# A change to a kernel

A Trainium2 kernel in raw Bass. Each change is traced through the code before it is run; then its result is given, and at the end why.

## The inputs

From the reference program:

~~~python
kernel_name = 'mk_sandwich_d1_jaxref_r4_2899e7'
_drawn_inputs = setup_inputs
def setup_inputs(seed: int=0):
    np.random.seed(seed)
    _w = jnp.asarray
    def _L0_attn_setup():
        import jax, jax.numpy as jnp
        import numpy as np
        B, S, DIM, HD = (64, 200, 256, 128)
        BASE = 10000.0
        def _rope(t, cos, sin):
            tr = t[..., 0::2]
            ti = t[..., 1::2]
            rr = tr * cos - ti * sin
            ri = tr * sin + ti * cos
            return jnp.stack([rr, ri], axis=-1).reshape(t.shape)
        key = jax.random.key(seed)
        ks = jax.random.split(key, 5)
        x = jax.random.normal(ks[0], (B, S, DIM), jnp.float32)
        si = DIM ** (-0.5)
        so = HD ** (-0.5)
        wq = jax.random.normal(ks[1], (HD, DIM), jnp.float32) * si
        wk = jax.random.normal(ks[2], (HD, DIM), jnp.float32) * si
        wv = jax.random.normal(ks[3], (HD, DIM), jnp.float32) * si
        wo = jax.random.normal(ks[4], (DIM, HD), jnp.float32) * so
        return {'x': x, 'wq': wq, 'wk': wk, 'wv': wv, 'wo': wo}
    _L0_attn_in = _L0_attn_setup()
    def _L0_ffn_setup():
        import jax, jax.numpy as jnp
        import numpy as np
        EPS = 1e-09
        RMS_EPS = 1e-06
        TOP_K = 2
        LOOPS = 2
        def _rmsnorm(x, w):
            var = jnp.mean(x * x, axis=-1, keepdims=True)
            return x * jax.lax.rsqrt(var + RMS_EPS) * w
        def _swiglu(x, w1, w3, w2):
            h = jax.nn.silu(x @ w1) * (x @ w3)
            return h @ w2
        key = jax.random.key(seed)
        ks = jax.random.split(key, 5)
        B, S, D, F, E = (4, 512, 256, 512, 8)
        z = jax.random.normal(ks[0], (B, S, D), dtype=jnp.float32)
        norm_w = jnp.ones((D,), dtype=jnp.float32)
        router_w = jax.random.normal(ks[1], (D, E), dtype=jnp.float32) * 0.02
        w1 = jax.random.normal(ks[2], (E, D, F), dtype=jnp.float32) * 0.02
        w3 = jax.random.normal(ks[3], (E, D, F), dtype=jnp.float32) * 0.02
        w2 = jax.random.normal(ks[4], (E, F, D), dtype=jnp.float32) * 0.02
        return {'z': z, 'norm_w': norm_w, 'router_w': router_w, 'w1': w1, 'w3': w3, 'w2': w2}
    _L0_ffn_in = _L0_ffn_setup()
    _d = {'L0_attn_x': _L0_attn_in['x'], 'L0_attn_wq': _L0_attn_in['wq'], 'L0_attn_wk': _L0_attn_in['wk'], 'L0_attn_wv': _L0_attn_in['wv'], 'L0_attn_wo': _L0_attn_in['wo'], 'L0_ffn_norm_w': _L0_ffn_in['norm_w'], 'L0_ffn_router_w': _L0_ffn_in['router_w'], 'L0_ffn_w1': _L0_ffn_in['w1'], 'L0_ffn_w3': _L0_ffn_in['w3'], 'L0_ffn_w2': _L0_ffn_in['w2']}
    _x0 = _d['L0_attn_x']
    _d['L0_attn_x'] = jax.random.normal(jax.random.fold_in(jax.random.key(seed), 1), (2, 2048, 256), dtype=_x0.dtype)
    del _x0
    return _d
def setup_inputs(seed=0):
    import zlib
    import numpy as np
    out = dict(_drawn_inputs(seed))
    spreads = {'L0_ffn_norm_w': (1.0, 0.6)}
    factors = {'L0_ffn_router_w': 4.253, 'L0_ffn_w1': 3.705, 'L0_ffn_w3': 3.655, 'L0_ffn_w2': 3.656}
    for name, (base, spread) in spreads.items():
        noise = np.random.default_rng([zlib.crc32(name.encode()), seed]).standard_normal(out[name].shape)
        drawn = base * np.exp(spread * noise) if base else spread * noise
        out[name] = jnp.asarray(drawn.astype(out[name].dtype))
    for name, factor in factors.items():
        out[name] = (out[name] * factor).astype(out[name].dtype)
    return out
~~~

## The kernel

This version passes the check below. Parts that the changes do not touch are left out, as marked.

~~~python
from contextlib import ExitStack
import concourse.bass as bass
import numpy as np
from concourse import mybir
ALU = mybir.AluOpType
ACT = mybir.ActivationFunctionType
AX = mybir.AxisListType
F32 = mybir.dt.float32
F16 = mybir.dt.float16
I32 = mybir.dt.int32
U32 = mybir.dt.uint32
ABSMAX = bass.bass_isa.ReduceOp.absmax
P = 128
B, S, D, HD = 2, 2048, 256, 128
NE, FF, LOOPS = 8, 512, 2
DC, FC = D // P, FF // P
NT = S // P
PAIRS = NT // 2
KB = S // 512
TILES = 2 * S // P + NE - 1
ROWS = TILES * P
UNROLL = 3
# ... lines 23 to 35 stand in the diff
    inv = np.float32(1.0) / np.float32(ROPE_BASE) ** (np.arange(0, HD, 2, dtype=np.float32) / np.float32(HD))
    ang = np.arange(S - 1, dtype=np.float32)[:, None] * inv[None, :]
    cos = np.concatenate([np.ones((1, HD // 2), np.float32), np.cos(ang)])
    sin = np.concatenate([np.zeros((1, HD // 2), np.float32), np.sin(ang)])
    return (np.stack([cos, sin, cos], axis=1) * np.float32(QKV_SCALE)).astype(np.float32)
def sandwich_kernel(nc, x, wq, wk, wv, wo, norm_w, router_w, w1, w3, w2, rope, out, sorted_rows, expert_rows):
    with ExitStack() as ctx:
        def sb(name, shape, dt=F32):
# ... lines 44 to 51 stand in the diff
        ones = sb("ones", [P, P])
        neg_half = sb("neg_half", [P, NT])
        norm_c = sb("norm_c", [P, DC])
        router_c = sb("router_c", [P, DC, NE])
# ... lines 56 to 66 stand in the diff
        silu_scale = sb("silu_scale", [P, 1])
        gate_scale = sb("gate_scale", [P, 1])
        y_unscale = sb("y_unscale", [P, 1])
        arena = sb("arena", [P, ARENA])
        used = [0]
        def take(words):
            a = arena[:, used[0] : used[0] + words]
            used[0] += words
            assert used[0] <= ARENA, used[0]
            return a
# ... lines 77 to 80 left out
        pT = take(2 * S // 2).bitcast(F16).rearrange("p (l s) -> p l s", l=2)
        tab = take(NT * 3 * HD // 2)
        rot = take(2 * 2 * 2 * HD).rearrange("p (u m n) -> p u m n", u=2, m=2)
        qk_tok = take(2 * 2 * HD).rearrange("p (u n) -> p u n", u=2)
        xn = take(2 * D).rearrange("p (u d) -> p u d", u=2)
        xT = take(2 * 2 * D // 2).bitcast(F16).rearrange("p (l u c t) -> p l u c t", l=2, u=2, c=DC)
        o_tok = take(HD)
# ... lines 88 to 95 stand in the diff
        stats = take(NT * 6).rearrange("p (t k) -> p t k", t=NT)
        mean_x = take(NT)
        rstd_x = take(NT)
        tmp_x = take(4 * NT).rearrange("p (k t) -> p k t", k=4)
# ... lines 100 to 102 left out
        row_rec = take(1)
# ... lines 104 to 107 left out
        y_rstd = take(1)
        y_shift = take(1)
        psum_s = ctx.enter_context(nc.psum_tensor("psum_s", [P, S], F32))
        psum_t = [ctx.enter_context(nc.psum_tensor(f"psum_t{i}", [P, 512], F32)) for i in range(2)]
        psum_o = ctx.enter_context(nc.psum_tensor("psum_o", [P, 512], F32))
        psum_y = ctx.enter_context(nc.psum_tensor("psum_y", [P, 512], F32))
        s_x = [sem(f"x_loaded{i}") for i in range(4)]
        s_attn_w = sem("attn_weights_loaded")
        s_small = sem("small_inputs_loaded")
        s_tab = sem("rope_loaded")
        s_raw = [sem(f"expert_loaded{e}") for e in range(NE)]
        s_zero_fill = sem("sorted_rows_zeroed")
# ... lines 120 to 124 left out
        s_wt_hi = sem("attn_weights_hi")
        s_wt_lo = sem("attn_weights_lo")
# ... lines 127 to 133 stand in the diff
        s_xn = sem("xn_ready")
        s_tx = sem("xn_turned")
# ... lines 136 to 138 left out
        s_v_hi = sem("v_hi")
# ... lines 140 to 151 left out
        s_pv = sem("weighted_values_ready")
        s_sum = sem("row_sum_ready")
        s_rec = sem("row_rec_ready")
        s_o_part = sem("o_part_ready")
        s_o = sem("o_ready")
        s_to = sem("o_turned")
# ... lines 158 to 163 left out
        s_yvar = sem("y_var_ready")
        s_yrstd = sem("y_rstd_ready")
# ... lines 166 to 171 stand in the diff
        block_stack = ctx.enter_context(ExitStack())
        block = block_stack.enter_context(nc.Block())
        @block.sync
        def _(sp):
# ... lines 176 to 194 stand in the diff
                    n = chunks * width
                    sp.dma_start(w_raw[:, at : at + n].rearrange("p (c f) -> p c f", c=chunks),
                                 w[e].rearrange("(c p) f -> p c f", p=P)).then_inc(s_raw[e], 16)
                    at += n
            sp.wait_ge(s_const, 3)
            for h in range(B):
# ... lines 201 to 207 stand in the diff
            nc.gpsimd.memset(ones[:, :], 1.0).then_inc(s_const, 1)
            nc.gpsimd.memset(zeros, 0.0).then_inc(s_const, 1)
# ... lines 210 to 213 left out
            nc.gpsimd.affine_select(out=before[:, :], in_=ones[:, :], compare_op=ALU.is_gt, fill=0.0,
                                    base=0, pattern=[[1, P]], channel_multiplier=-1).then_inc(s_const, 1)
# ... lines 216 to 238 stand in the diff
                    if not (isinstance(n, int) and n == 0):
                        pool.wait_ge(s_tqk, n)
                    c = rot[:, u, 0, :].rearrange("p (m c k) -> p m c k", m=2, c=2)
                    s = rot[:, u, 1, :].rearrange("p (m c k) -> p m c k", m=2, c=2)
# ... lines 243 to 269 stand in the diff
            act.wait_ge(s_wt, 2)
            for m in range(3):
                src = psum_t[m // 2][:, (m % 2) * D : (m % 2 + 1) * D].rearrange("p (c n) -> p c n", c=DC)
                nc.scalar.activation(wqkvT[:, :, 0, m * HD : (m + 1) * HD], src, ACT.Copy,
                                     scale=scale_a[:, m : m + 1]).then_inc(s_wt_hi, 1)
            nc.scalar.activation(woT[:, 0, :], psum_t[1][:, D : 2 * D], ACT.Copy,
                                 scale=scale_a[:, 3:4]).then_inc(s_wt_hi, 1)
            def x_hi(n):
                act.wait_ge(s_tx, n + 1)
                nc.scalar.activation(xT[:, 0, :, :, :].rearrange("p u c t -> p (u c t)"), psum_t[0][:, :],
                                     ACT.Copy).then_inc(s_xt_hi, 1)
            def v_hi(n, i):
                for u in range(2):
                    act.wait_ge(s_qkv, 2 * n + u + 1)
                    nc.scalar.activation(v_sb[:, bass.ds((2 * i + u) * 2 * HD, HD)],
                                         psum_s[:, u * 512 + 2 * HD : u * 512 + 3 * HD], ACT.Copy,
                                         scale=QKV_SCALE).then_inc(s_v_hi, 1)
            def qk_hi(n, i):
                act.wait_ge(s_tqk, n + 1)
                nc.scalar.activation(qkT[:, 0, :, bass.ds(i * 2 * P, 2 * P)],
                                     psum_t[1][:, :].rearrange("p (m t) -> p m t", m=2), ACT.Copy).then_inc(s_qk_hi, 1)
            def p_hi(t, g):
# ... lines 292 to 304 stand in the diff
                if new:
                    act.wait_ge(s_negmax, t + 1)
                    for h in range(2):
                        if turn:
                            act.wait_ge(s_tp, 4 * (t - 1) + 2 * h + 2)
# ... lines 310 to 339 stand in the diff
                dve_steps[0] += 1
                ins.then_inc(s_dve, 1)
                dve.wait_ge(s_dve, dve_steps[0])
            def powers(amax, pow2, scale, signal):
                link(nc.vector.tensor_scalar(amax, amax, 2.0**-60, None, ALU.max))
# ... lines 345 to 352 stand in the diff
            link(nc.vector.tensor_scalar(alpha[:, :], alpha[:, :], 2.0 ** (-2 * (W_EXP - 4)) / float(np.sqrt(HD)), None, ALU.mult))
            link(nc.vector.tensor_scalar(neg_alpha[:, :], alpha[:, :], -1.0, None, ALU.mult))
            link(nc.vector.tensor_tensor(attn_eps[:, :], scale_a[:, 2:3], scale_a[:, 3:4], ALU.mult))
            link(nc.vector.tensor_scalar(attn_eps[:, :], attn_eps[:, :], X_SCALE * QKV_SCALE, None, ALU.mult))
            link(nc.vector.tensor_tensor(attn_eps[:, :], attn_eps[:, :], attn_eps[:, :], ALU.mult))
            nc.vector.tensor_scalar(attn_eps[:, :], attn_eps[:, :], LN_EPS, None, ALU.mult).then_inc(s_scale_a, 1)
            dve.wait_ge(s_wt_hi, 4)
            for m in range(3):
                src = psum_t[m // 2][:, (m % 2) * D : (m % 2 + 1) * D].rearrange("p (c n) -> p c n", c=DC)
                at = slice(m * HD, (m + 1) * HD)
                nc.vector.scalar_tensor_tensor(wqkvT[:, :, 1, at], src, scale_a[:, m : m + 1], wqkvT[:, :, 0, at],
# ... lines 364 to 395 stand in the diff
                        dve.wait_ge(s_tx, n)
                    nc.vector.tensor_scalar(xn[:, u, :], x_sb[:, tile_of(2 * n + u)], mean_x[:, bass.ds(2 * i + u, 1)],
                                            rstd_x[:, bass.ds(2 * i + u, 1)], ALU.subtract, ALU.mult).then_inc(s_xn, 1)
            def x_lo(n):
                dve.wait_ge(s_xt_hi, n + 1)
                nc.vector.tensor_tensor(xT[:, 1, :, :, :].rearrange("p u c t -> p (u c t)"), psum_t[0][:, :],
                                        xT[:, 0, :, :, :].rearrange("p u c t -> p (u c t)"), ALU.subtract).then_inc(s_xt_lo, 1)
# ... lines 403 to 421 left out
            def qk_lo(n, i):
                dve.wait_ge(s_qk_hi, n + 1)
                at = bass.ds(i * 2 * P, 2 * P)
                nc.vector.tensor_tensor(qkT[:, 1, :, at], psum_t[1][:, :].rearrange("p (m t) -> p m t", m=2),
                                        qkT[:, 0, :, at], ALU.subtract).then_inc(s_qk_lo, 1)
            def p_lo(t, g):
                dve.wait_ge(s_p_hi, 4 * t + g + 1)
                at = slice(g * 512, (g + 1) * 512)
                nc.vector.scalar_tensor_tensor(pT[:, 1, at], psum_t[g % 2][:, :], P_SCALE, pT[:, 0, at],
                                               ALU.mult, ALU.subtract).then_inc(s_p_lo, 1)
            def half_max(t, h):
# ... lines 433 to 449 stand in the diff
                if new:
                    half_max(t, 1)
                    dve.wait_ge(s_max, 2 * t + 2)
                    nc.vector.scalar_tensor_tensor(neg_max, row_max[:, 0:1], row_max[:, 1:2], neg_alpha[:, 0:1],
                                                   ALU.max, ALU.mult).then_inc(s_negmax, 1)
                if turn:
                    p_lo(t - 1, 2)
                    p_lo(t - 1, 3)
                if fin:
                    dve.wait_ge(s_proj, t - 1)
                    nc.vector.bn_stats(y_stats, psum_y[:, D : 2 * D]).then_inc(s_ystat, 1)
                    dve.wait_ge(s_ystat, t - 1)
                    dve.sem_inc(s_held, 1)
                    nc.vector.bn_aggr(y_mv, y_stats).then_inc(s_ymv, 1)
# ... lines 464 to 516 stand in the diff
            pe.wait_ge(s_attn_w, 64)
            for m in range(4):
                for c in range(DC):
                    at = (m % 2) * D + c * P
                    last = nc.tensor.transpose(psum_t[m // 2][:, at : at + P], attn_raw[:, m, c * P : (c + 1) * P], ident[:, :])
                if m % 2:
                    last.then_inc(s_wt, 1)
            def turn_x(n):
# ... lines 525 to 533 left out
                last.then_inc(s_tx, 1)
            def qkv(n):
                pe.wait_ge(s_xt_lo, n + 1)
                for u in range(2):
# ... lines 538 to 542 left out
                    last.then_inc(s_qkv, 1)
            def turn_qk(n):
                if not (isinstance(n, int) and n == 0):
                    pe.wait_ge(s_qk_lo, n)
                for u in range(2):
                    pe.wait_ge(s_qk, 2 * n + u + 1)
                    for m in range(2):
                        last = nc.tensor.transpose(psum_t[1][:, (2 * m + u) * P : (2 * m + u + 1) * P],
                                                   qk_tok[:, u, m * HD : (m + 1) * HD], ident[:, :])
                last.then_inc(s_tqk, 1)
            def turn_p(t, g):
                pe.wait_ge(s_exp, 2 * t + g // 2 + 1)
                for k in range(4):
                    kc = 4 * g + k
                    last = nc.tensor.transpose(psum_t[g % 2][:, k * P : (k + 1) * P], probs[:, kc * P : (kc + 1) * P], ident[:, :])
                last.then_inc(s_tp, 1)
            def scores(i, kb):
                for k, (lq, lk) in enumerate(((0, 0), (0, 1), (1, 0))):
# ... lines 561 to 567 stand in the diff
                            pe.wait_ge(s_p_lo, 4 * t - 6 + g + 1)
                        turn_p(t - 1, g)
                if new:
                    for h in range(2):
                        if turn:
                            pe.wait_ge(s_exp, 2 * t - 1 + h)
                        scores(i, 2 * h)
# ... lines 575 to 581 stand in the diff
                    for g in range(2, 4):
                        pe.wait_ge(s_p_lo, 4 * (t - 1) + g - 1)
                        turn_p(t - 1, g)
                if fin:
                    pe.wait_ge(s_o_lo, t - 1)
                    for k, (lo, lw) in enumerate(((0, 0), (0, 1), (1, 0))):
                        last = nc.tensor.matmul(psum_y[:, D : 2 * D], oT[:, lo, :], woT[:, lw, :], start=(k == 0), stop=(k == 2))
                    last.then_inc(s_proj, 1)
                if turn:
                    if fin:
                        pe.wait_ge(s_o, t - 1)
                    for kc in range(NT):
# ... lines 594 to 596 left out
                        nc.tensor.matmul(psum_o[:, 0 : 2 * HD], pT[:, 0, at], v_sb[:, kc * 2 * HD : (kc + 1) * 2 * HD],
                                         start=(kc == 0), stop=False, skip_group_check=True)
                        last = nc.tensor.matmul(psum_o[:, 0:HD], pT[:, 1, at], v_tiles[:, kc, 0, :],
                                                start=False, stop=(kc == NT - 1), skip_group_check=True)
                    last.then_inc(s_pv, 1)
# ... lines 602 to 625 stand in the diff
        z_rows = z_aug.rearrange("p (t w) -> p t w", w=ZW)
        x_tile = take(UNROLL * ZW).rearrange("p (u w) -> p u w", u=UNROLL)
        x_row = take(D)
        e_xT = take(2 * D // 2).bitcast(F16).rearrange("p (l c t) -> p l c t", l=2, c=DC)
# ... lines 630 to 740 left out
        def _(sp):
            def load(k, i, u):
                s = k * TILES + i * UNROLL + u
                if not (isinstance(s, int) and s < UNROLL):
                    sp.wait_ge(s_xrow, s - UNROLL + 1)
                rows = bass.ds((i * UNROLL + u) * P, P)
                sp.dma_start(x_tile[:, u, :], sorted_rows[order[k][1]][rows, :]).then_inc(s_ldx[u], 16)
            def store(k, i, u):
                sp.wait_ge(s_yrow, k * TILES + i * UNROLL + u + 1)
                rows = bass.ds((i * UNROLL + u) * P, P)
                sp.dma_start(expert_rows[order[k][1]][rows, :], y_row[:, u, :]).then_inc(s_sty[u], 16)
            def all_scattered(k):
                sp.wait_ge(s_scat[order[k][1]], 16 * 2 * NT * (order[k][0] + 1))
# ... lines 754 to 769 left out
            for c in range(2 * B):
                t = c * NT // 2
                sp.wait_ge(s_out_r, t + NT // 2)
                sp.dma_start(out_view[:, t : t + NT // 2, :], src[:, t : t + NT // 2, :]).then_inc(s_out, 16)
# ... lines 774 to 853 left out
                def x_hi(s):
                    act.wait_ge(s_te, s + 1)
                    nc.scalar.activation(e_xT[:, 0, :, :].rearrange("p c t -> p (c t)"), psum_x, ACT.Copy).then_inc(s_ex_hi, 1)
# ... lines 857 to 892 left out
            def link(ins):
                dve_steps[0] += 1
                ins.then_inc(s_dve, 1)
                dve.wait_ge(s_dve, dve_steps[0])
# ... lines 897 to 1245 left out
~~~

## The check

Each version is built for the chip and then run in the instruction-level simulator with its race detector on. The run must end, and the outputs must be finite and agree with the reference within bounds. A version can fail by a data race, a semaphore race, a deadlock, NaN or inf, wrong values, a read of memory that it has not written, or a refusal by the build. The simulator fills memory that was never written with NaN and refuses most reads of bytes that still belong to an earlier tile.

## Change 1, to the kernel above

~~~diff
--- before.py
+++ after.py
@@ -23,13 +23,14 @@
 ZW = D + 4
 GROUP = 512
 NG = (2 * DC * FF + FC * D) // GROUP
+SPLITS = 2
 EW = NG * 2 * GROUP
 LN_EPS, RMS_EPS, GATE_EPS = 1e-5, 1e-6, 1e-9
 W_EXP = 9
 X_SCALE = 2.0**11
 QKV_SCALE = 2.0**-15
 P_SCALE = 2.0**14
-ARENA = 19700
+ARENA = 18670
 EXP_BITS = 0x7F800000
 ROPE_BASE = 10000.0
 def rope_table():
@@ -44,8 +45,10 @@
             return ctx.enter_context(nc.sbuf_tensor(name, shape, dt))
         def sem(name):
             return ctx.enter_context(nc.semaphore(name))
-        w_raw = sb("w_raw", [P, NE * NG * GROUP])
-        w_split = w_raw[:, :].bitcast(F16)
+        w_all = sb("w_all", [P, (NE * NG + SPLITS) * GROUP])
+        w_raw = w_all[:, SPLITS * GROUP :]
+        w_split = w_all[:, :].bitcast(F16)
+        zeros = w_all[:, 0 : 3 * ZW]
         x_sb = sb("x_sb", [P, B * NT * D])
         ident = sb("ident", [P, P])
         before = sb("before", [P, P])
@@ -56,11 +59,11 @@
         amax_a = sb("amax_a", [P, 4])
         pow_a = sb("pow_a", [P, 4])
         scale_a = sb("scale_a", [P, 4])
-        amax_g = sb("amax_g", [P, NE, NG])
+        amax_g = sb("amax_g", [P, NE * NG])
         amax_f = sb("amax_f", [P, 8])
         pow_f = sb("pow_f", [P, 3])
         scale_f = sb("scale_f", [P, 3])
-        scale_wn = sb("scale_wn", [P, 2 * DC])
+        scale_g = sb("scale_g", [P, NE, NG])
         alpha = sb("alpha", [P, 1])
         neg_alpha = sb("neg_alpha", [P, 1])
         attn_eps = sb("attn_eps", [P, 1])
@@ -88,8 +91,7 @@
         o_part = take(HD)
         oT = take(2 * P // 2).bitcast(F16).rearrange("p (l t) -> p l t", l=2)
         y_norm = take(D)
-        w_tmp = take(2 * GROUP).rearrange("p (u n) -> p u n", u=2)
-        zeros = take(3 * ZW)
+        w_tmp = take(GROUP)
         attn_raw = probs[:, 0 : 4 * D].rearrange("p (m n) -> p m n", m=4)
         wqkvT = take(DC * 2 * 3 * HD // 2).bitcast(F16).rearrange("p (c l n) -> p c l n", c=DC, l=2)
         woT = take(2 * D // 2).bitcast(F16).rearrange("p (l n) -> p l n", l=2)
@@ -127,7 +129,11 @@
         s_amax_f = sem("expert_amax_parts")
         s_all_f = sem("expert_amax_ready")
         s_scale_f = sem("expert_scales_ready")
-        s_wsplit = sem("expert_weights_steps")
+        s_amax_g = sem("group_amax_ready")
+        s_w_hi = sem("expert_weights_hi")
+        s_w_tmp = sem("expert_weights_scaled")
+        s_w_lo = sem("expert_weights_lo_by_pool")
+        s_w_lo_v = sem("expert_weights_lo_by_vector")
         s_dve = sem("vector_steps")
         s_var_x = sem("ln_variance_ready")
         s_rstd_x = sem("ln_rstd_ready")
@@ -166,6 +172,7 @@
         s_yshift = sem("y_shift_ready")
         s_ynorm = sem("y_norm_ready")
         s_x1 = sem("x1_ready")
+        FILLS = 16 * B * (TILES // 3)
         dve_steps = [0]
         def tile_of(j):
             return bass.ds(j * D, D)
@@ -176,19 +183,21 @@
             x_view = x.rearrange("b (t p) d -> p (b t) d", p=P)
             x_dst = x_sb[:, :].rearrange("p (t d) -> p t d", d=D)
             q = B * NT // 4
-            sp.dma_start(x_dst[:, 0:q, :], x_view[:, 0:q, :]).then_inc(s_x[0], 16)
+            def load_x(c):
+                sp.dma_start(x_dst[:, c * q : (c + 1) * q, :], x_view[:, c * q : (c + 1) * q, :]).then_inc(s_x[c], 16)
             for m, w in enumerate((wq, wk, wv)):
                 sp.dma_start(attn_raw[:, m, :], w).then_inc(s_attn_w, 16)
             sp.dma_start(attn_raw[:, 3, :].rearrange("p (c h) -> p c h", c=DC),
                          wo.rearrange("(c p) h -> p c h", p=P)).then_inc(s_attn_w, 16)
-            for c in range(1, 4):
-                sp.dma_start(x_dst[:, c * q : (c + 1) * q, :], x_view[:, c * q : (c + 1) * q, :]).then_inc(s_x[c], 16)
-                if c == 1:
-                    sp.dma_start(tab.rearrange("p (t k) -> p t k", t=NT),
-                                 rope.rearrange("(t p) c k -> p t (c k)", p=P)).then_inc(s_tab, 16)
-                    with nc.allow_non_contiguous_dma(reason="256 values"):
-                        sp.dma_start(norm_c[:, :], norm_w.rearrange("(c p) -> p c", p=P)).then_inc(s_small, 16)
-                    sp.dma_start(router_c[:, :, :], router_w.rearrange("(c p) e -> p c e", p=P)).then_inc(s_small, 16)
+            load_x(0)
+            load_x(1)
+            sp.dma_start(tab.rearrange("p (t k) -> p t k", t=NT),
+                         rope.rearrange("(t p) c k -> p t (c k)", p=P)).then_inc(s_tab, 16)
+            load_x(2)
+            load_x(3)
+            with nc.allow_non_contiguous_dma(reason="256 values"):
+                sp.dma_start(norm_c[:, :], norm_w.rearrange("(c p) -> p c", p=P)).then_inc(s_small, 16)
+            sp.dma_start(router_c[:, :, :], router_w.rearrange("(c p) e -> p c e", p=P)).then_inc(s_small, 16)
             for e in range(NE):
                 at = e * NG * GROUP
                 for w, chunks, width in ((w1, DC, FF), (w3, DC, FF), (w2, FC, D)):
@@ -201,7 +210,7 @@
                 for t in range(0, TILES, 3):
                     sp.dma_start(sorted_rows[h][t * P : (t + 3) * P, :].rearrange("(t p) d -> p t d", p=P),
                                  zeros.rearrange("p (t d) -> p t d", t=3)).then_inc(s_zero_fill, 16)
-            sp.wait_ge(s_zero_fill, 16 * B * (TILES // 3))
+            sp.wait_ge(s_zero_fill, FILLS)
         @block.gpsimd
         def _(pool):
             nc.gpsimd.memset(ident[:, :], 0.0).then_inc(s_const, 1)
@@ -216,23 +225,6 @@
             pool.wait_ge(s_const, 6)
             pool.wait_ge(s_amax_a, 1)
             nc.gpsimd.partition_all_reduce(amax_a[:, :], amax_a[:, :], P, ABSMAX).then_inc(s_all_a, 1)
-            pool.wait_ge(s_amax_f, 1)
-            nc.gpsimd.partition_all_reduce(amax_f[:, 0:3], amax_f[:, 0:3], P, ABSMAX).then_inc(s_all_f, 1)
-            def split_group(e, g):
-                n = NG * e + g
-                raw = w_raw[:, n * GROUP : (n + 1) * GROUP]
-                both = w_split[:, 2 * n * GROUP : 2 * (n + 1) * GROUP]
-                by = scale_wn[:, g : g + 1] if g < 2 * DC else scale_f[:, 2:3]
-                tmp = w_tmp[:, n % 2, :]
-                if g == 0:
-                    pool.wait_ge(s_raw[e], 48)
-                nc.gpsimd.tensor_scalar(tmp, raw, by, 1.0, ALU.mult, ALU.mult).then_inc(s_wsplit, 1)
-                pool.wait_ge(s_wsplit, 3 * n + 1)
-                nc.gpsimd.tensor_scalar(both[:, 0:GROUP], tmp, 1.0, 1.0, ALU.mult, ALU.mult).then_inc(s_wsplit, 1)
-                pool.wait_ge(s_wsplit, 3 * n + 2)
-                nc.gpsimd.tensor_tensor(both[:, GROUP:], tmp, both[:, 0:GROUP], ALU.subtract).then_inc(s_wsplit, 1)
-                pool.wait_ge(s_wsplit, 3 * n + 3)
-            groups = [(e, g) for e in range(NE) for g in range(NG)]
             def rotate(n):
                 for u in range(2):
                     pool.wait_ge(s_rot, 2 * n + u + 1)
@@ -243,27 +235,46 @@
                     o = qk_tok[:, u, :].rearrange("p (m c k) -> p m c k", m=2, c=2)
                     nc.gpsimd.tensor_tensor(o[:, :, 0, :], c[:, :, 0, :], s[:, :, 0, :], ALU.subtract)
                     nc.gpsimd.tensor_tensor(o[:, :, 1, :], c[:, :, 1, :], s[:, :, 1, :], ALU.add).then_inc(s_qk, 1)
-            def normalise(t):
+            def split(group, done):
+                if not (isinstance(done, int) and done == 0):
+                    pool.wait_ge(s_w_lo, done)
+                raw = w_raw[:, bass.ds(group * GROUP, GROUP)]
+                scale = scale_g[:, :, :].rearrange("p e g -> p (e g)")[:, bass.ds(group, 1)]
+                nc.gpsimd.tensor_tensor(w_tmp, raw, scale.to_broadcast([P, GROUP]), ALU.mult).then_inc(s_w_tmp, 1)
+                pool.wait_ge(s_w_tmp, done + 1)
+                pool.wait_ge(s_w_hi, group + 1)
+                nc.gpsimd.tensor_tensor(w_split[:, bass.ds(group * 2 * GROUP + GROUP, GROUP)], w_tmp,
+                                        w_split[:, bass.ds(group * 2 * GROUP, GROUP)], ALU.subtract).then_inc(s_w_lo, 1)
+            def normalise(t, splits):
                 pool.wait_ge(s_yvar, t + 1)
                 nc.gpsimd.tensor_tensor(y_rstd, y_var, neg_half[:, 0:1], ALU.pow).then_inc(s_yrstd, 1)
                 pool.wait_ge(s_yrstd, t + 1)
                 nc.gpsimd.tensor_tensor(y_shift, y_negmean, y_rstd, ALU.mult).then_inc(s_yshift, 1)
+                if splits is not None:
+                    split(splits, splits - PAIRS)
                 pool.wait_ge(s_ynorm, t + 1)
                 nc.gpsimd.tensor_tensor(x_sb[:, tile_of(t)], x_sb[:, tile_of(t)], y_norm, ALU.add).then_inc(s_x1, 1)
-            pool.wait_ge(s_scale_f, 1)
+                if splits is not None:
+                    split(splits + 1, splits + 1 - PAIRS)
             for b in range(B):
+                if b:
+                    pool.wait_ge(s_amax_f, 1)
+                    nc.gpsimd.partition_all_reduce(amax_f[:, 0:3], amax_f[:, 0:3], P, ABSMAX).then_inc(s_all_f, 1)
                 pool.wait_ge(s_var_x, b + 1)
                 nc.gpsimd.tensor_tensor(rstd_x, tmp_x[:, 3, :], neg_half[:, :], ALU.pow).then_inc(s_rstd_x, 1)
                 n0 = b * PAIRS
+                if b:
+                    pool.wait_ge(s_scale_f, 1)
                 rotate(n0)
+                if b:
+                    split(0, 0)
                 with pool.Fori(1, PAIRS) as i:
                     rotate(n0 + i)
-                if b == 0:
-                    for e, g in groups:
-                        split_group(e, g)
+                    if b:
+                        split(SPLITS * i, i)
                 t0 = b * NT
                 with pool.Fori(0, NT) as i:
-                    normalise(t0 + i)
+                    normalise(t0 + i, SPLITS * (PAIRS + i) if b else None)
         @block.scalar
         def _(act):
             act.wait_ge(s_scale_a, 1)
@@ -292,13 +303,38 @@
                 act.wait_ge(s_tp, 4 * t + g + 1)
                 nc.scalar.activation(pT[:, 0, g * 512 : (g + 1) * 512], psum_t[g % 2][:, :], ACT.Copy,
                                      scale=P_SCALE).then_inc(s_p_hi, 1)
-            def step(t, new, turn, fin):
+            def split_hi(group):
+                nc.scalar.activation(w_split[:, bass.ds(group * 2 * GROUP, GROUP)], w_raw[:, bass.ds(group * GROUP, GROUP)],
+                                     ACT.Copy, scale=scale_g[:, :, :].rearrange("p e g -> p (e g)")[:, bass.ds(group, 1)]
+                                     ).then_inc(s_w_hi, 1)
+            def split_pair(i):
+                if not (isinstance(i, int) and i == 0):
+                    act.wait_ge(s_w_lo, i)
+                    act.wait_ge(s_w_lo_v, i)
+                for g in range(SPLITS):
+                    split_hi(SPLITS * i + g)
+            def step(t, i, new, turn, fin, norm, split):
                 if turn:
                     p_hi(t - 1, 0)
                     p_hi(t - 1, 1)
                 if fin:
+                    act.wait_ge(s_pv, t - 1)
+                    act.wait_ge(s_rec, t - 1)
+                    nc.scalar.activation(o_part, psum_o[:, HD : 2 * HD], ACT.Copy, scale=row_rec).then_inc(s_o_part, 1)
+                if norm:
+                    act.wait_ge(s_yshift, t - 2)
+                    nc.scalar.activation(y_norm, psum_y[:, D : 2 * D], ACT.Identity, bias=y_shift,
+                                         scale=y_rstd).then_inc(s_ynorm, 1)
+                if split:
+                    act.wait_ge(s_w_lo, PAIRS + SPLITS * i)
+                    if isinstance(i, int) and i == 0:
+                        act.wait_ge(s_w_lo_v, PAIRS)
+                    split_hi(SPLITS * (PAIRS + i))
+                if fin:
                     act.wait_ge(s_to, t - 1)
                     nc.scalar.activation(oT[:, 0, :], psum_y[:, 0:P], ACT.Copy).then_inc(s_o_hi, 1)
+                if split:
+                    split_hi(SPLITS * (PAIRS + i) + 1)
                 if turn:
                     p_hi(t - 1, 2)
                     p_hi(t - 1, 3)
@@ -310,30 +346,36 @@
                         nc.scalar.activation(probs[:, h * S // 2 : (h + 1) * S // 2],
                                              psum_s[:, h * S // 2 : (h + 1) * S // 2], ACT.Exp, bias=neg_max,
                                              scale=alpha[:, 0:1], accum_out=row_sum[:, h : h + 1]).then_inc(s_exp, 1)
-                if fin:
-                    act.wait_ge(s_yshift, t - 1)
-                    nc.scalar.activation(y_norm, psum_y[:, D : 2 * D], ACT.Identity, bias=y_shift,
-                                         scale=y_rstd).then_inc(s_ynorm, 1)
-                if turn:
-                    act.wait_ge(s_pv, t)
-                    act.wait_ge(s_rec, t)
-                    nc.scalar.activation(o_part, psum_o[:, HD : 2 * HD], ACT.Copy, scale=row_rec).then_inc(s_o_part, 1)
             for b in range(B):
+                last = b == B - 1
                 n0 = b * PAIRS
                 x_hi(n0)
-                with act.Fori(0, PAIRS - 1) as i:
+                v_hi(n0, 0)
+                x_hi(n0 + 1)
+                if last:
+                    act.wait_ge(s_scale_f, 1)
+                    act.wait_ge(s_zero_fill, FILLS)
+                    split_pair(0)
+                with act.Fori(1, PAIRS - 1) as i:
                     v_hi(n0 + i, i)
+                    qk_hi(n0 + i - 1, i - 1)
                     x_hi(n0 + i + 1)
-                    qk_hi(n0 + i, i)
+                    if last:
+                        split_pair(i)
                 v_hi(n0 + PAIRS - 1, PAIRS - 1)
+                qk_hi(n0 + PAIRS - 2, PAIRS - 2)
+                if last:
+                    split_pair(PAIRS - 1)
                 qk_hi(n0 + PAIRS - 1, PAIRS - 1)
                 t0 = b * NT
-                step(t0, True, False, False)
-                step(t0 + 1, True, True, False)
-                with act.Fori(2, NT) as i:
-                    step(t0 + i, True, True, True)
-                step(t0 + NT, False, True, True)
-                step(t0 + NT + 1, False, False, True)
+                step(t0, 0, True, False, False, False, last)
+                step(t0 + 1, 1, True, True, False, False, last)
+                step(t0 + 2, 2, True, True, True, False, last)
+                with act.Fori(3, NT) as i:
+                    step(t0 + i, i, True, True, True, True, last)
+                step(t0 + NT, NT, False, True, True, True, False)
+                step(t0 + NT + 1, NT + 1, False, False, True, True, False)
+                step(t0 + NT + 2, NT + 2, False, False, False, True, False)
         @block.vector
         def _(dve):
             def link(ins):
@@ -345,8 +387,27 @@
                 link(nc.vector.tensor_scalar(pow2.bitcast(I32), amax.bitcast(I32), EXP_BITS, None, ALU.bitwise_and))
                 link(nc.vector.tensor_scalar(scale.bitcast(I32), pow2.bitcast(I32), -1.0,
                                              float((W_EXP + 2 * 127) << 23), ALU.mult, ALU.add))
+            def row_stats(b):
+                for c in range(2 * b, 2 * b + 2):
+                    dve.wait_ge(s_x[c], 16)
+                with dve.Fori(0, NT) as i:
+                    nc.vector.bn_stats(stats[:, bass.ds(i, 1), :].rearrange("p a k -> p (a k)"),
+                                       x_sb[:, tile_of(b * NT + i)]).then_inc(s_dve, 1)
+                dve_steps[0] += NT
+                dve.wait_ge(s_dve, dve_steps[0])
+            def row_variance():
+                half_mean, half_m2 = (lambda k: stats[:, :, 3 * k + 1]), (lambda k: stats[:, :, 3 * k + 2])
+                link(nc.vector.tensor_tensor(tmp_x[:, 0, :], half_mean(0), half_mean(1), ALU.subtract))
+                link(nc.vector.tensor_tensor(tmp_x[:, 1, :], half_m2(0), half_m2(1), ALU.add))
+                link(nc.vector.tensor_tensor(tmp_x[:, 2, :], tmp_x[:, 0, :], tmp_x[:, 0, :], ALU.mult))
+                link(nc.vector.tensor_scalar(tmp_x[:, 1, :], tmp_x[:, 1, :], 1.0 / D, LN_EPS, ALU.mult, ALU.add))
+                link(nc.vector.scalar_tensor_tensor(tmp_x[:, 3, :], tmp_x[:, 2, :], 0.25, tmp_x[:, 1, :], ALU.mult, ALU.add))
+                link(nc.vector.tensor_tensor(mean_x, half_mean(0), half_mean(1), ALU.add))
+                nc.vector.tensor_scalar(mean_x, mean_x, 0.5, None, ALU.mult).then_inc(s_var_x, 1)
             dve.wait_ge(s_attn_w, 64)
             nc.vector.tensor_reduce(amax_a[:, :], attn_raw, AX.X, ALU.max, apply_absolute_value=True).then_inc(s_amax_a, 1)
+            row_stats(0)
+            row_variance()
             dve.wait_ge(s_all_a, 1)
             powers(amax_a[:, :], pow_a[:, :], scale_a[:, :], None)
             link(nc.vector.tensor_tensor(alpha[:, :], pow_a[:, 0:1], pow_a[:, 1:2], ALU.mult))
@@ -364,32 +425,46 @@
                                                ALU.mult, ALU.subtract).then_inc(s_wt_lo, 1)
             nc.vector.scalar_tensor_tensor(woT[:, 1, :], psum_t[1][:, D : 2 * D], scale_a[:, 3:4], woT[:, 0, :],
                                            ALU.mult, ALU.subtract).then_inc(s_wt_lo, 1)
-            for e in range(NE):
-                dve.wait_ge(s_raw[e], 48)
-                src = w_raw[:, e * NG * GROUP : (e + 1) * NG * GROUP].rearrange("p (g n) -> p g n", g=NG)
-                link(nc.vector.tensor_reduce(amax_g[:, e, :], src, AX.X, ALU.max, apply_absolute_value=True))
-            dve.wait_ge(s_small, 32)
-            link(nc.vector.tensor_reduce(amax_f[:, 0:NG], amax_g[:, :, :].rearrange("p e g -> p g e"), AX.X, ALU.max))
-            for m in range(2):
-                link(nc.vector.tensor_tensor(amax_f[:, m * DC : (m + 1) * DC], amax_f[:, m * DC : (m + 1) * DC],
-                                             norm_c[:, :], ALU.mult))
-            for m in range(3):
-                link(nc.vector.tensor_reduce(amax_f[:, m : m + 1], amax_f[:, m * DC : (m + 1) * DC], AX.X, ALU.max,
-                                             apply_absolute_value=True))
-            nc.vector.tensor_scalar(amax_f[:, 6:7], amax_f[:, 0:1], 1.0, None, ALU.mult).then_inc(s_amax_f, 1)
-            dve.wait_ge(s_all_f, 1)
-            powers(amax_f[:, 0:3], pow_f[:, :], scale_f[:, :], None)
-            for m in range(2):
-                link(nc.vector.tensor_scalar(scale_wn[:, m * DC : (m + 1) * DC], norm_c[:, :], scale_f[:, m : m + 1],
-                                             None, ALU.mult))
-            link(nc.vector.tensor_scalar(silu_scale[:, :], pow_f[:, 0:1], 2.0**-W_EXP / X_SCALE, None, ALU.mult))
-            link(nc.vector.tensor_scalar(gate_scale[:, :], scale_f[:, 0:1], 2.0**-21 / X_SCALE, None, ALU.mult))
-            link(nc.vector.tensor_tensor(y_unscale[:, :], pow_f[:, 0:1], pow_f[:, 1:2], ALU.mult))
-            link(nc.vector.tensor_tensor(y_unscale[:, :], y_unscale[:, :], pow_f[:, 2:3], ALU.mult))
-            link(nc.vector.tensor_scalar(y_unscale[:, :], y_unscale[:, :], 2.0 ** (21 - 3 * W_EXP), None, ALU.mult))
-            for c in range(DC):
-                link(nc.vector.tensor_scalar(router_c[:, c, :], router_c[:, c, :], norm_c[:, c : c + 1], None, ALU.mult))
-            nc.vector.tensor_scalar(amax_f[:, 7:8], amax_f[:, 0:1], 1.0, None, ALU.mult).then_inc(s_scale_f, 1)
+            def group_amax(t):
+                n = NE * NG // NT
+                src = w_raw[:, bass.ds(t * n * GROUP, n * GROUP)].rearrange("p (g k) -> p g k", g=n)
+                nc.vector.tensor_reduce(amax_g[:, bass.ds(t * n, n)], src, AX.X, ALU.max,
+                                        apply_absolute_value=True).then_inc(s_amax_g, 1)
+            def expert_amax():
+                dve.wait_ge(s_amax_g, NT)
+                dve.wait_ge(s_small, 32)
+                link(nc.vector.tensor_reduce(amax_f[:, 0:NG], amax_g[:, :].rearrange("p (e g) -> p g e", g=NG), AX.X, ALU.max))
+                for m in range(2):
+                    link(nc.vector.tensor_tensor(amax_f[:, m * DC : (m + 1) * DC], amax_f[:, m * DC : (m + 1) * DC],
+                                                 norm_c[:, :], ALU.mult))
+                for m in range(3):
+                    link(nc.vector.tensor_reduce(amax_f[:, m : m + 1], amax_f[:, m * DC : (m + 1) * DC], AX.X, ALU.max,
+                                                 apply_absolute_value=True))
+                nc.vector.tensor_scalar(amax_f[:, 6:7], amax_f[:, 0:1], 1.0, None, ALU.mult).then_inc(s_amax_f, 1)
+            def expert_scales():
+                dve.wait_ge(s_all_f, 1)
+                powers(amax_f[:, 0:3], pow_f[:, :], scale_f[:, :], None)
+                for m in range(2):
+                    link(nc.vector.tensor_scalar(scale_g[:, 0, m * DC : (m + 1) * DC], norm_c[:, :], scale_f[:, m : m + 1],
+                                                 None, ALU.mult))
+                link(nc.vector.tensor_copy(scale_g[:, 0, 2 * DC :], scale_f[:, 2:3].to_broadcast([P, NG - 2 * DC])))
+                link(nc.vector.tensor_copy(scale_g[:, 1:, :], scale_g[:, 0:1, :].to_broadcast([P, NE - 1, NG])))
+                link(nc.vector.tensor_scalar(silu_scale[:, :], pow_f[:, 0:1], 2.0**-W_EXP / X_SCALE, None, ALU.mult))
+                link(nc.vector.tensor_scalar(gate_scale[:, :], scale_f[:, 0:1], 2.0**-21 / X_SCALE, None, ALU.mult))
+                link(nc.vector.tensor_tensor(y_unscale[:, :], pow_f[:, 0:1], pow_f[:, 1:2], ALU.mult))
+                link(nc.vector.tensor_tensor(y_unscale[:, :], y_unscale[:, :], pow_f[:, 2:3], ALU.mult))
+                link(nc.vector.tensor_scalar(y_unscale[:, :], y_unscale[:, :], 2.0 ** (21 - 3 * W_EXP), None, ALU.mult))
+                for c in range(DC):
+                    link(nc.vector.tensor_scalar(router_c[:, c, :], router_c[:, c, :], norm_c[:, c : c + 1], None, ALU.mult))
+                nc.vector.tensor_scalar(amax_f[:, 7:8], amax_f[:, 0:1], 1.0, None, ALU.mult).then_inc(s_scale_f, 1)
+            def split_lo(i):
+                n = SPLITS * i + 1
+                dve.wait_ge(s_w_hi, n + 1)
+                nc.vector.scalar_tensor_tensor(w_split[:, bass.ds(n * 2 * GROUP + GROUP, GROUP)],
+                                               w_raw[:, bass.ds(n * GROUP, GROUP)],
+                                               scale_g[:, :, :].rearrange("p e g -> p (e g)")[:, bass.ds(n, 1)],
+                                               w_split[:, bass.ds(n * 2 * GROUP, GROUP)], ALU.mult,
+                                               ALU.subtract).then_inc(s_w_lo_v, 1)
             def x_norm(n, i):
                 for u in range(2):
                     if not (isinstance(n, int) and n == 0):
@@ -433,17 +508,25 @@
                 dve.wait_ge(s_scores, 2 * t + h + 1)
                 nc.vector.tensor_reduce(row_max[:, h : h + 1], psum_s[:, h * S // 2 : (h + 1) * S // 2], AX.X,
                                         ALU.max).then_inc(s_max, 1)
-            def step(t, new, turn, fin):
+            def step(t, new, turn, fin, norm, amax):
+                if turn:
+                    p_lo(t - 1, 0)
+                    p_lo(t - 1, 1)
+                if fin:
+                    dve.wait_ge(s_o_part, t - 1)
+                    if norm:
+                        dve.wait_ge(s_to, t - 2)
+                    nc.vector.scalar_tensor_tensor(o_tok, psum_o[:, 0:HD], row_rec, o_part, ALU.mult,
+                                                   ALU.add).then_inc(s_o, 1)
                 if turn:
                     dve.wait_ge(s_exp, 2 * t)
                     nc.vector.tensor_scalar(row_sum[:, 0:1], row_sum[:, 0:1], row_sum[:, 1:2], P_SCALE,
                                             ALU.add, ALU.mult).then_inc(s_sum, 1)
+                if new:
+                    half_max(t, 0)
+                if turn:
                     dve.wait_ge(s_sum, t)
                     nc.vector.reciprocal(row_rec, row_sum[:, 0:1]).then_inc(s_rec, 1)
-                    p_lo(t - 1, 0)
-                    p_lo(t - 1, 1)
-                if new:
-                    half_max(t, 0)
                 if fin:
                     dve.wait_ge(s_o_hi, t - 1)
                     nc.vector.tensor_tensor(oT[:, 1, :], psum_y[:, 0:P], oT[:, 0, :], ALU.subtract).then_inc(s_o_lo, 1)
@@ -464,53 +547,49 @@
                     dve.wait_ge(s_ymv, t - 1)
                     nc.vector.tensor_scalar(y_var, y_mv[:, 1:2], attn_eps[:, 0:1], None, ALU.add)
                     nc.vector.tensor_scalar(y_negmean, y_mv[:, 0:1], -1.0, None, ALU.mult).then_inc(s_yvar, 1)
-                if turn:
-                    dve.wait_ge(s_o_part, t)
-                    if fin:
-                        dve.wait_ge(s_to, t - 1)
-                    nc.vector.scalar_tensor_tensor(o_tok, psum_o[:, 0:HD], row_rec, o_part, ALU.mult,
-                                                   ALU.add).then_inc(s_o, 1)
+                if amax:
+                    group_amax(t)
             for b in range(B):
-                for c in range(2 * b, 2 * b + 2):
-                    dve.wait_ge(s_x[c], 16)
-                with dve.Fori(0, NT) as i:
-                    nc.vector.bn_stats(stats[:, bass.ds(i, 1), :].rearrange("p a k -> p (a k)"),
-                                       x_sb[:, tile_of(b * NT + i)]).then_inc(s_dve, 1)
-                dve_steps[0] += NT
-                dve.wait_ge(s_dve, dve_steps[0])
-                half_mean, half_m2 = (lambda k: stats[:, :, 3 * k + 1]), (lambda k: stats[:, :, 3 * k + 2])
-                link(nc.vector.tensor_tensor(tmp_x[:, 0, :], half_mean(0), half_mean(1), ALU.subtract))
-                link(nc.vector.tensor_tensor(tmp_x[:, 1, :], half_m2(0), half_m2(1), ALU.add))
-                link(nc.vector.tensor_tensor(tmp_x[:, 2, :], tmp_x[:, 0, :], tmp_x[:, 0, :], ALU.mult))
-                link(nc.vector.tensor_scalar(tmp_x[:, 1, :], tmp_x[:, 1, :], 1.0 / D, LN_EPS, ALU.mult, ALU.add))
-                link(nc.vector.scalar_tensor_tensor(tmp_x[:, 3, :], tmp_x[:, 2, :], 0.25, tmp_x[:, 1, :], ALU.mult, ALU.add))
-                link(nc.vector.tensor_tensor(mean_x, half_mean(0), half_mean(1), ALU.add))
-                nc.vector.tensor_scalar(mean_x, mean_x, 0.5, None, ALU.mult).then_inc(s_var_x, 1)
+                last = b == B - 1
+                if b == 0:
+                    dve.wait_ge(s_tab, 16)
+                else:
+                    expert_amax()
+                    row_variance()
+                    expert_scales()
                 dve.wait_ge(s_rstd_x, b + 1)
                 link(nc.vector.tensor_scalar(rstd_x, rstd_x, X_SCALE, None, ALU.mult))
-                if b == 0:
-                    dve.wait_ge(s_tab, 16)
                 n0 = b * PAIRS
                 x_norm(n0, 0)
                 x_lo(n0)
-                def pair(n, i, more):
+                def pair(n, i, before, more):
                     if more:
                         x_norm(n + 1, i + 1)
                     v_and_rotation(n, i)
                     if more:
                         x_lo(n + 1)
-                    qk_lo(n, i)
-                pair(n0, 0, True)
+                    if before:
+                        qk_lo(n - 1, i - 1)
+                    if last:
+                        split_lo(i)
+                pair(n0, 0, False, True)
                 with dve.Fori(1, PAIRS - 1) as i:
-                    pair(n0 + i, i, True)
-                pair(n0 + PAIRS - 1, PAIRS - 1, False)
+                    pair(n0 + i, i, True, True)
+                pair(n0 + PAIRS - 1, PAIRS - 1, True, False)
+                qk_lo(n0 + PAIRS - 1, PAIRS - 1)
+                if b == 0:
+                    for e in range(NE):
+                        dve.wait_ge(s_raw[e], 48)
                 t0 = b * NT
-                step(t0, True, False, False)
-                step(t0 + 1, True, True, False)
-                with dve.Fori(2, NT) as i:
-                    step(t0 + i, True, True, True)
-                step(t0 + NT, False, True, True)
-                step(t0 + NT + 1, False, False, True)
+                step(t0, True, False, False, False, b == 0)
+                step(t0 + 1, True, True, False, False, b == 0)
+                step(t0 + 2, True, True, True, False, b == 0)
+                with dve.Fori(3, NT) as i:
+                    step(t0 + i, True, True, True, True, b == 0)
+                step(t0 + NT, False, True, True, True, False)
+                if not last:
+                    row_stats(b + 1)
+                step(t0 + NT + 1, False, False, True, True, False)
         @block.tensor
         def _(pe):
             pe.wait_ge(s_const, 5)
@@ -561,7 +640,7 @@
                     last = nc.tensor.matmul(psum_s[:, kb * 512 : (kb + 1) * 512], qkT[:, lq, 0, bass.ds(i * P, P)],
                                             qkT[:, lk, 1, kb * 512 : (kb + 1) * 512], start=(k == 0), stop=(k == 2))
                 return last
-            def step(t, i, new, turn, fin):
+            def step(t, i, new, turn, fin, norm):
                 if turn:
                     for g in range(2):
                         if fin:
@@ -575,7 +654,7 @@
                         scores(i, 2 * h + 1).then_inc(s_scores, 1)
                 if fin:
                     pe.wait_ge(s_o, t - 1)
-                    if not (isinstance(t, int) and t == 2):
+                    if norm:
                         pe.wait_ge(s_ynorm, t - 2)
                     nc.tensor.transpose(psum_y[:, 0:P], o_tok, ident[:, :]).then_inc(s_to, 1)
                 if turn:
@@ -602,24 +681,27 @@
             for b in range(B):
                 n0 = b * PAIRS
                 turn_x(n0)
-                def pair(n, more):
+                def pair(n, before, more):
                     qkv(n)
+                    if before:
+                        turn_qk(n - 1)
                     if more:
                         turn_x(n + 1)
-                    turn_qk(n)
-                pair(n0, True)
+                pair(n0, False, True)
                 with pe.Fori(1, PAIRS - 1) as i:
-                    pair(n0 + i, True)
-                pair(n0 + PAIRS - 1, False)
+                    pair(n0 + i, True, True)
+                pair(n0 + PAIRS - 1, True, False)
+                turn_qk(n0 + PAIRS - 1)
                 t0 = b * NT
                 pe.wait_ge(s_qk_lo, n0 + PAIRS)
                 pe.wait_ge(s_rot, 2 * (n0 + PAIRS))
-                step(t0, 0, True, False, False)
-                step(t0 + 1, 1, True, True, False)
-                with pe.Fori(2, NT) as i:
-                    step(t0 + i, i, True, True, True)
-                step(t0 + NT, None, False, True, True)
-                step(t0 + NT + 1, None, False, False, True)
+                step(t0, 0, True, False, False, False)
+                step(t0 + 1, 1, True, True, False, False)
+                step(t0 + 2, 2, True, True, True, False)
+                with pe.Fori(3, NT) as i:
+                    step(t0 + i, i, True, True, True, True)
+                step(t0 + NT, None, False, True, True, True)
+                step(t0 + NT + 1, None, False, False, True, True)
         used[0] = 0
         z_aug = take(B * NT * ZW)
         slots = 4
~~~

### Trace

1. The diff, in order:
   - `SPLITS = 2`, `ARENA` 19700 to 18670.
   - `w_all` gets two extra groups in front. `w_raw` is shifted by 1024 words, `w_split` starts at word 0, and `zeros` is `w_all[:, 0:780]`.
   - `amax_g` is flattened, `scale_g` [P, 8, 6] replaces `scale_wn`, and `w_tmp` shrinks to 512 words.
   - New semaphores: `s_amax_g`, `s_w_hi`, `s_w_tmp`, `s_w_lo`, `s_w_lo_v`. `FILLS` is named.
   - SP loads are reordered.
   - Pool: the block of splits is removed, and `split` is woven into `rotate` and `normalise`.
   - Scalar: `split_hi` and `split_pair` are added, `qk_hi` lags by one pair, `step` gets `norm` and `split`, and `o_part` and `y_norm` move to later steps.
   - Vector: `row_stats`, `row_variance`, `group_amax`, `expert_amax`, `expert_scales` and `split_lo` appear. `s_o` moves a step later, and the reciprocal moves after `half_max(t, 0)`.
   - Tensor: `turn_qk` lags by a pair, and `norm` gates the `s_ynorm` wait.

2. Does it fit SBUF? `w_all` 50*512*4 = 102400, `x_sb` 32768, three 512-byte tiles 1536, `neg_half`/`norm_c`/`router_c` 136, the `_a` triple 48, `amax_g` 192, `amax_f`/`pow_f`/`scale_f` 56, `scale_g` 192, six one-word tiles 24, arena 74680. The sum is 212032 bytes. The Trainium skill's SBUF page gives about 208 KiB usable, 212992 bytes. Under 300 bytes of 32-byte rounding still fits. The attention arena loses 512 + 780 = 1292 words against a constant lowered by 1030, so that phase fits. Takes of the later phases are left out.

3. Does the shifted layout overwrite live data? Split group g occupies words 512g to 512g+511, which is raw group g-2. Groups 0 and 1 cover `zeros`, and Scalar waits `s_zero_fill >= FILLS` = 16*2*13 = 416 first. `split_pair(i)` waits `s_w_lo >= i` and `s_w_lo_v >= i`, so both readers of pair i-1 are finished before it is overwritten. Pool's low half of group 2i waits `s_w_hi >= 2i+1`, and Vector's of 2i+1 waits `2i+2`. Pair phase is ordered.

4. Do the pairs run to the end? With i = 1: Tensor runs `qkv(1)`, `turn_qk(0)`, `turn_x(2)`. Scalar runs `v_hi(1)`, `qk_hi(0)`, `x_hi(2)`, `split_pair(1)`. Vector runs `x_norm`, rotation, `x_lo(2)`, `qk_lo(0)`, `split_lo(1)`. The orders agree. In the second batch `expert_amax` feeds Pool's reduction, `row_variance` gives `s_var_x` 2, and `expert_scales` gives `s_scale_f`, matching Pool's wait order. Some waits of `turn_x`, `qkv` and the rotation are in omitted lines, but nothing printed blocks.

5. Is `row_rec` safe with its moved users? In step t Scalar reads it after `s_rec >= t-1`. Vector reads it after `s_o_part >= t-1`, then takes the reciprocal for `s_rec` t. The Scalar read has completed, and Vector's own read is covered before the reciprocal by its wait `s_sum >= t`, on the `tensor_scalar` that it issues after that read. The new value reaches Vector's own next read through Scalar's `s_rec` wait and `s_o_part`. `o_tok` is guarded by `s_to >= t-2`, or at t = 18 by the preceding batch's `s_o_hi` chain. This closes.

6. Who increments `s_w_lo`? Only Pool's `split`; Vector uses `s_w_lo_v`. In batch 1, `split(0, 0)` and seven loop trips `split(SPLITS * i, i)` bring it to 8 = PAIRS. The remaining 32 groups come from `normalise(t0 + i, SPLITS * (PAIRS + i))`, two for each row.

7. When does Scalar require them? In `step`, with `split` true for the last batch, `act.wait_ge(s_w_lo, PAIRS + SPLITS * i)`:
   - i = 0 (t = 16): 8, met.
   - i = 1 (t = 17): 10.
   - i = 2: 12.
   - i = 15: 38.

   The value 10 needs both splits of Pool's `normalise(16, 16)`.

8. When can `normalise(16, 16)` make those two increments? Its first line is `pool.wait_ge(s_yvar, t + 1)`, so 17. Vector increments `s_yvar` once per step with `fin`. Batch 0 has `fin` at t = 2 to 17, which gives 16. The call for t0 = 16 has `fin` False and t0+1 = 17 has `fin` False. The 17th increment belongs to step 18, after `s_proj >= 17`.

9. Can Vector reach that increment while Scalar stands in step 17? Vector's step 18 begins with `p_lo(17, 0)`, which waits `s_p_hi >= 4*17 + 0 + 1` = 69. Scalar issues `p_hi(17, 0)` at the start of its own step 18. Scalar's step 17 has issued `p_hi(16, 0)` and `p_hi(16, 1)`, and the `fin` and `norm` parts are skipped. It then stands at `s_w_lo >= 10`, before `p_hi(16, 2)` and before row 17's exponentials. Vector cannot even finish its step 17, since `p_lo(16, 2)` follows the stopped `p_hi(16, 2)`.

10. Could the first of Pool's two increments release something? No: Pool is held at `s_yvar` 17 before either. Past that, `split(splits + 1, ...)` follows `pool.wait_ge(s_ynorm, 17)`, and Scalar issues that `y_norm` only at t = 19, where `norm` waits `s_yshift >= 17`. So 10 also depends on Scalar's step 19.

11. Does the parameter order change this? The signature is `step(t, i, new, turn, fin, norm, split)` and the call is `step(t0 + 1, 1, True, True, False, False, last)`. So `split` is `last`, true at b = 1. In batch 0 Pool passes None and Scalar passes False, so that batch does not meet the wait.

12. Remaining places: `group_amax(t)` covers 3 groups per step, 16 steps, 48 groups, after all `s_raw` waits. `row_stats(1)` reads batch 1's `x_sb` while Pool updates only batch 0's tiles. `scale_g` is written before `s_scale_f`. No earlier fault appears.

13. Weighing: the cycle is Scalar at step 17 on `s_w_lo` 10, Pool on `s_yvar` 17, Vector and Tensor on Scalar's later work. It depends on no timing and comes before any output of batch 1. The forecast is that the run stops without completing.

Verdict before the run: it deadlocks (chance of passing: 3 in 100).

### Result

The version deadlocked.

~~~text
DeadlockException: Deadlock detected!
simulate(): machine quiescent with 55 timeline(s) still parked — deadlock:
  core 0 I-1608: parked on SemWait { wait: SyncWait { sync_type: semaphore, id: 150, ant_name: Some("pT_hi"), wait_mode: sem_ge_imm, wait_value: Some(67), wait_reg: None }, receive_overhead_ns: 7 }
  core 0 I-2421: parked on SemWait { wait: SyncWait { sync_type: semaphore, id: 151, ant_name: Some("pT_lo"), wait_mode: sem_ge_imm, wait_value: Some(67), wait_reg: None }, receive_overhead_ns: 29 }
[cut]
~~~

## Trying a fix

Steps 7 to 10 found this cycle. The message's pT_hi 67 is 4*16+2+1, Vector's `p_lo(16, 2)`, unissued because Scalar stands at `s_w_lo` 10. The pT_lo 67 is likely Tensor's wait for that group, in an omitted line. The list is cut, so `s_w_lo` itself is unseen.

~~~diff
--- before.py
+++ after.py
@@ -327,13 +327,12 @@
                                          scale=y_rstd).then_inc(s_ynorm, 1)
                 if split:
-                    act.wait_ge(s_w_lo, PAIRS + SPLITS * i)
-                    if isinstance(i, int) and i == 0:
-                        act.wait_ge(s_w_lo_v, PAIRS)
-                    split_hi(SPLITS * (PAIRS + i))
+                    act.wait_ge(s_w_lo, PAIRS + SPLITS * (i - 3))
+                    act.wait_ge(s_w_lo_v, PAIRS)
+                    split_hi(SPLITS * (PAIRS + i - 3))
                 if fin:
                     act.wait_ge(s_to, t - 1)
                     nc.scalar.activation(oT[:, 0, :], psum_y[:, 0:P], ACT.Copy).then_inc(s_o_hi, 1)
                 if split:
-                    split_hi(SPLITS * (PAIRS + i) + 1)
+                    split_hi(SPLITS * (PAIRS + i - 3) + 1)
                 if turn:
                     p_hi(t - 1, 2)
@@ -369,12 +368,12 @@
                 qk_hi(n0 + PAIRS - 1, PAIRS - 1)
                 t0 = b * NT
-                step(t0, 0, True, False, False, False, last)
-                step(t0 + 1, 1, True, True, False, False, last)
-                step(t0 + 2, 2, True, True, True, False, last)
+                step(t0, 0, True, False, False, False, False)
+                step(t0 + 1, 1, True, True, False, False, False)
+                step(t0 + 2, 2, True, True, True, False, False)
                 with act.Fori(3, NT) as i:
                     step(t0 + i, i, True, True, True, True, last)
-                step(t0 + NT, NT, False, True, True, True, False)
-                step(t0 + NT + 1, NT + 1, False, False, True, True, False)
-                step(t0 + NT + 2, NT + 2, False, False, False, True, False)
+                step(t0 + NT, NT, False, True, True, True, last)
+                step(t0 + NT + 1, NT + 1, False, False, True, True, last)
+                step(t0 + NT + 2, NT + 2, False, False, False, True, last)
         @block.vector
         def _(dve):
~~~

Scalar now splits for row j in step j+3, just after that row's `y_norm`. Its wait for 8+2j needs only Pool's finished row j-1, so the cycle is gone. Steps 3 to 18 still cover groups 16 to 47, and both overwrite guards remain. The risk is a fault behind the deadlock, in the omitted expert phase with its shifted weights or smaller arena. The printed chains all close, so a pass is more likely than not. Chance of passing: 82 in 100.

The patched version passed the check.

The pass confirms that moving Scalar's splits to row i-3 ends the cycle and hides no second fault the check can see; the patched version was not run on a chip. The fault is cured. Splitting beside steps 0 to 2 is given up for steps 16 to 18, and the repeated `s_w_lo_v` wait is redundant after step 3. The reading of `pT_lo` rests on an omitted line.

## Why change 1 failed

The rule comes from the code: a wait must not need an increment that depends on later work of the waiting engine. Before the change, Pool did all three operations of each group itself, in one block of the first batch, and inside that block waited only for its own `s_wsplit` steps and the loaded weights, so Scalar waited for no count of splits and no split waited for Scalar. In-order engine queues would hang a chip too (not run).

The trace in hindsight. The forecast was right. Steps 7 to 10 hold and decided it. The space doubt of step 2 is settled as far as the build goes, since a simulation ran, though its rounding rule was a guess. The later arena phases that it left out also passed with the patched version. Step 4 rested partly on omitted waits; the stop inside row 16's work shows that the last batch's pair phase had finished on Scalar, and the patched version ran to the end.

To carry over. When background work is interleaved into a software-pipelined loop across engines, compute for each wait which row of the other engine supplies the count, and check that this row does not need a later step of the waiting engine, above all in the first trips.
